# A change to a kernel

A Trainium2 kernel in raw Bass. Each change is traced through the code before it is run; then its result is given, and at the end why.

## The inputs

From the reference program:

~~~python
kernel_name = 'mk_macaron_d1_jaxref_r4_6a38c8'
~~~

The reference program's inputs, by name, type and shape:

~~~text
L0_attn_resid: float32 [2, 1024, 1024]
L0_attn_Wq: float32 [1024, 1024]
L0_attn_Wk: float32 [1024, 256]
L0_attn_Wv: float32 [1024, 256]
L0_attn_Wo: float32 [1024, 1024]
L0_ffn_gate_w: float32 [8, 1024]
L0_ffn_base_w: float32 [1024, 1024]
L0_ffn_base_b: float32 [1024]
L0_ffn_lora_A: float32 [8, 16, 1024]
L0_ffn_lora_B: float32 [8, 1024, 16]
~~~

## The kernel

This version passes the check below. Parts that the changes do not touch are left out, as marked.

~~~python
from contextlib import ExitStack
import numpy as np
import concourse.bass as bass
from concourse import mybir
F32 = mybir.dt.float32
F32R = mybir.dt.float32r
BF16 = mybir.dt.bfloat16
U32 = mybir.dt.uint32
ALU = mybir.AluOpType
ACT = mybir.ActivationFunctionType
P = 128
B, T, D = 2, 1024, 1024
N = B * T
KC = D // P
NT = N // P
HALF = 512
NH, NKV, DH = 32, 8, 32
G = NH // NKV
NG = B * NKV
# ... lines 20 to 32 left out
def ffn_weights(nc, ctx, name):
    def pair(n, shape):
        return [ctx.enter_context(nc.sbuf_tensor(f"{name}_{n}_{part}", shape, F32R)) for part in ("hi", "lo")]
# ... lines 36 to 39 left out
def ffn_stage(nc, name, x_src, x_dst, base_b, consts, ident, chunk_loaded, prep=None, attn=None):
    RAW = 3
    WARM = 16
    PIECE = KC * D // NT
    with ExitStack() as ctx:
        def sb(n, shape, dt):
            return ctx.enter_context(nc.sbuf_tensor(f"{name}_{n}", shape, dt))
        def sem(n):
            return ctx.enter_context(nc.semaphore(f"{name}_{n}"))
        fw = ffn_weights(nc, ctx, name)
        (wt_hi, wt_lo), (bt_hi, bt_lo) = fw["wt"], fw["bt"]
        if prep:
            early = prep["early"]
# ... lines 53 to 88 left out
        ps = attn["ps"] if attn else ctx.enter_context(nc.psum_tensor(f"{name}_ps", [P, 8, HALF], F32))
        hT_ps = ps[:, 0:2, :].rearrange("p a (c n) -> p (a c) n", n=P)
        PARTS = [slice(0, 400), slice(400, 800), slice(800, D)]
        def part_ps(part, par):
            return ps[:, 2 + part + (par if part == 2 else 0), 0:PARTS[part].stop - PARTS[part].start]
        def gl_ps(par, a, z):
            at = D - PARTS[2].start
# ... lines 96 to 115 left out
        if prep:
            copy_stored = sem("copy_stored")
            early_loaded = sem("early_loaded")
# ... lines 119 to 180 left out
        def _(sp):
# ... lines 182 to 212 left out
            def step(i, t, u, more):
                if attn and more >= 2 and not first_tile(t):
                    sp.wait_ge(wo_done, 2 * t + 2)
                    load_ctx(sp, t + 2, u % 2)
                if more >= 3:
                    s = (u + 3) % 4
                    sp.wait_ge(stored[s], (i + (u + 3) // 4) * 16 + (16 if s == 3 else 0))
                    load_x(sp, t + 3, s)
                if early_tile(t) is not None:
                    sp.wait_ge(stored[u], 16 + (16 if u == 3 else 0))
                    sp.dma_start(early[:, u, :], x_dst[u * P:(u + 1) * P, :]).then_inc(early_loaded, 16)
                if prep:
                    sp.wait_ge(wq_lo_done, 4 * i + (u + 1))
                    sp.dma_start(wq_raw[:, u % 2, :], prep["Wq"][bass.ds((2 * i + u // 2) * P, P), (u % 2) * PIECE:(u % 2 + 1) * PIECE]).then_inc(wq_loaded[u % 2], 16)
                    half = slice((u % 2) * P // 2, (u % 2 + 1) * P // 2)
                    sp.dma_start(prep["copy"]["wt"][bass.ds(2 * i + u // 2, 1), half, :].rearrange("c p n -> (c p) n"),
                                 prep["ffn_w"][bass.ds(2 * i + u // 2, 1), half, :].rearrange("c p n -> (c p) n")).then_inc(copy_stored, 16)
                sp.wait_ge(ffn_added, 3 * t + 6)
                sp.dma_start(x_dst[bass.ds(t * P, P), :], x_ring[:, u, :]).then_inc(stored[u], 16)
# ... lines 232 to 240 left out
        def _(pool):
# ... lines 242 to 255 left out
        def _(pe):
# ... lines 257 to 271 left out
            def turn_h(t):
# ... lines 273 to 277 left out
                for c in range(KC):
                    last = pe.transpose(hT_ps[:, c, :], h[:, c * P:(c + 1) * P], ident[:])
                last.then_inc(h_turned, 1)
            def base(t, par, part, landing=False):
# ... lines 282 to 289 left out
                for c in range(KC):
                    if landing:
                        pe.wait_ge(w_lo_done, c + 1)
                    last = split_products(pe, out, hT_hi[:, par, c, :], hT_lo[:, par, c, :],
# ... lines 294 to 296 left out
            def pair_chunk(t, c, parts):
                pe.wait_ge(hT_lo_done, t + 1)
                pe.wait_ge(w_lo_done, c + 1)
                for part in parts:
                    cols = slice(PARTS[part].start, WIDE if part == 2 else PARTS[part].stop)
                    last = split_products(pe, pair_ps[t][part], hT_hi[:, t, c, :], hT_lo[:, t, c, :],
# ... lines 303 to 316 left out
            def project(t, u, banks, added):
                par = u % 2
                pe.wait_ge(ctx_loaded[par], 32 * (t // 2) + 32)
                for half in range(2):
# ... lines 321 to 323 left out
                    for c in range(KC):
                        last = split_products(pe, banks[:, half, :], ctxT[par][:, 0, c, :], ctxT[par][:, 1, c, :],
# ... lines 326 to 368 left out
            def step(i, t, u, more):
                if more >= 1:
                    turn_h(t + 1)
                base(t, u % 2, 0)
                turn_low(t, more >= 1)
                if attn and more >= 2 and not first_tile(t):
                    project(t + 2, u + 2, wo_ps, 2 * t + 5)
                base(t, u % 2, 1)
                lora(t, u % 2)
                if more >= 1:
                    base(t + 1, (u + 1) % 2, 2)
            run_tiles(pe, step)
        @block.scalar
        def _(act):
# ... lines 383 to 442 left out
            def step(i, t, u, more):
                gap_exp(t)
                act.wait_ge(ffn_done, 3 * t + 1)
                if more >= 1:
                    high_hT(t + 1, (u + 1) % 2)
                high_lowT(t)
                if more >= 2:
                    deviation(t + 2)
                if early_tile(t) is not None:
                    act.wait_ge(early_step, 4 * u + 3)
                    act.activation(early_std[:], early_mv[:, 1:2], ACT.Sqrt, bias=eps[:, 0:1]).then_inc(early_std_ready, 1)
                if prep:
                    high_wq(i, u)
            run_tiles(act, step)
        @block.vector
        def _(dve):
# ... lines 459 to 532 left out
            def low_landed(c):
                dve.wait_ge(w_hi_done, c + 1)
                lo, hi, scale = (wt_lo[:, c, :], wt_hi[:, c, :], 0.5) if c < KC else (bt_lo[:], bt_hi[:], 2.0)
# ... lines 536 to 590 left out
            def step(i, t, u, more):
                routing(t, u % 2)
                if more >= 1:
                    low_hT(t + 1, (u + 1) % 2)
                low_lowT(t)
                if more >= 2:
                    if attn and not first_tile(t):
                        add_projection(i, t + 2, u + 2)
                    layer_norm(i, t + 2, u + 2)
                if early_tile(t) is not None:
                    early_norm(u)
                add_ffn(t, u)
            run_tiles(dve, step)
def qkv_stage(nc, x_src, wq, early, w, consts, ident, scr):
    NCH = T // HALF
    TC = HALF // P
    KV = NKV * DH
    WRAW = 4
    NO = KC + KV // P
    with ExitStack() as ctx:
        def sb(n, shape, dt):
            return ctx.enter_context(nc.sbuf_tensor(f"qkv_{n}", shape, dt))
        def sem(n):
            return ctx.enter_context(nc.semaphore(f"qkv_{n}"))
# ... lines 615 to 634 left out
        ps = ctx.enter_context(nc.psum_tensor("qkv_ps", [P, 8, HALF], F32))
# ... lines 636 to 670 left out
        def _(sp):
            def load_x(t, slot):
                sp.wait_ge(h_ready, t + 1)
                sp.dma_start(x_ring[:, slot, :], x_src[bass.ds(t * P, P), :]).then_inc(x_loaded[slot], 16)
# ... lines 675 to 686 left out
        def _(pe):
            pe.sem_inc(h_ready, 2 + TC)
            pe.sem_inc(ln_step, 4 * TC)
            pe.sem_inc(std_ready, TC)
            for loaded in x_loaded:
                pe.sem_inc(loaded, 16 * TC // 2)
            pe.sem_inc(cos_done, 4)
            pe.sem_inc(rope_done, 2)
            pe.sem_inc(lo_done, 2)
            pe.sem_inc(v_copied, 2)
            for first_free in (hT_lo_done, h_turned, v_done, ln_step):
                pe.sem_inc(first_free, 1)
            for first_free in out_stored + v_stored:
                pe.sem_inc(first_free, 16)
            def turn_h(b, t, first_tiles=False):
# ... lines 702 to 708 left out
                rows = early[:, t, :] if first_tiles else h
                for c in range(KC):
                    last = pe.transpose(hT_ps[:, c, :], rows[:, c * P:(c + 1) * P], ident[:])
                last.then_inc(h_turned, 1)
            for t in range(TC):
                turn_h(0, t, first_tiles=True)
            def step(b, ch, more):
                pe.wait_ge(hT_lo_done, b * (NCH * TC) + ((ch + 1) * TC + 1))
                for o in range(NO):
                    g = ch * NO + o
                    if o == KC:
                        pe.wait_ge(wkv_lo_done, KC)
                    pe.wait_ge(cos_done, b * (NCH * NO) + (g + 1))
                    wh, wl = (wq_hi, wq_lo) if o < KC else (wkv_hi, wkv_lo)
                    cols = slice((o % KC) * P, (o % KC + 1) * P)
                    for c in range(KC):
                        last = split_products(pe, ps[:, 2 + g % 4, :], wh[:, c, cols], wl[:, c, cols],
                                              hT_hi[:, ch, c, :], hT_lo[:, ch, c, :], c == 0, c == KC - 1)
                    last.then_inc(proj_done, 1)
                    if more and o % 2 == 1 and o // 2 < TC:
                        turn_h(b, (ch + 1) * TC + o // 2)
                for s in range(TC):
                    t = ch * TC + s
                    pe.wait_ge(v_copied, b * (NCH * TC) + (t + 1))
                    for c in range(KC):
                        tok = slice(s * P, (s + 1) * P)
                        last = split_products(pe, ps[:, 6 + t % 2, 0:KV], hT_hi[:, ch, c, tok], hT_lo[:, ch, c, tok],
                                              wkv_hi[:, c, KV:2 * KV], wkv_lo[:, c, KV:2 * KV], c == 0, c == KC - 1)
                    last.then_inc(v_done, 1)
            run_chunks(pe, step)
        @block.scalar
        def _(act):
# ... lines 741 to 743 left out
            def high_hT(b, t, early=False):
                tile = b * (NCH * TC) + t
                act.wait_ge(h_turned, tile + 2)
                act.activation(hT_hi[:, (t // TC) % NCH, :, (t % TC) * P:(t % TC + 1) * P],
                               turned_ps[t % 2 if early else 0], ACT.Copy).then_inc(hT_hi_done, 1)
            def high_out(b, g):
                act.wait_ge(rope_done, b * (NCH * NO) + (g + 3))
                act.wait_ge(out_stored[g % 2], b * (NCH * NO * 16) + (g // 2) * 32 + 16)
                act.activation(rope_hi[:, g % 2, :], rope[:, g % 2, :], ACT.Copy).then_inc(hi_done, 1)
            def store_out(b, g):
# ... lines 754 to 757 left out
                for part, buf in enumerate((rope_hi, rope_lo)):
                    q_group = scr[("q_hi", "q_lo")[part]][bass.ds(b * NKV + o % KC, 1), ch, :, :]
                    rows = q_group.rearrange("n r t -> (n r) t") if o < KC \
                        else k_rows[part][bass.ds(b * KV + (o - KC) * P, P), cols]
                    act.dma_start(rows, buf[:, g % 2, :].bitcast(F32)).then_inc(out_stored[g % 2], 16)
            def store_v(b, t):
                act.wait_ge(v_copied, b * (NCH * TC) + (t + 3))
                dst = scr["v"][bass.ds(b * NKV, NKV), t * P:(t + 1) * P, :].rearrange("n t d -> t n d")
                act.dma_start(dst, v_out[:, t % 2, :].rearrange("p (n d) -> p n d", d=DH)).then_inc(v_stored[t % 2], 16)
# ... lines 767 to 769 left out
            for j in range(KC):
                act.wait_ge(wkv_loaded[j % WRAW], 32 * (j // WRAW + 1))
                act.activation(wkv_hi[:, j, :], wkv_raw[:, j % WRAW, :], ACT.Copy).then_inc(wkv_hi_done, 1)
            def step(b, ch, more):
                act.wait_ge(v_done, b * (NCH * TC) + (ch * TC + 1))
                for o in range(NO):
                    g = ch * NO + o
                    if more and o % 2 == 0 and o // 2 < TC:
                        deviation(b, (ch + 1) * TC + o // 2)
                    if o >= 1:
                        high_out(b, g - 1)
                    if o >= 2:
                        store_out(b, g - 2)
                    if more and o % 2 == 1 and o // 2 < TC:
                        high_hT(b, (ch + 1) * TC + o // 2)
                for s in range(TC):
                    t = ch * TC + s
                    act.wait_ge(v_done, b * (NCH * TC) + (t + 2))
                    act.wait_ge(v_stored[t % 2], b * (NCH * TC * 8) + (t // 2) * 16 + 16)
                    act.activation(v_out[:, t % 2, :], ps[:, 6 + t % 2, 0:KV], ACT.Copy).then_inc(v_copied, 1)
                    if s == 0:
                        high_out(b, ch * NO + NO - 1)
                    elif s < 3:
                        store_out(b, ch * NO + NO - 3 + s)
                    store_v(b, t)
# ... lines 795 to 799 left out
        def _(pool):
# ... lines 801 to 820 left out
        def _(dve):
            def moments(b, t):
                dve.wait_ge(x_loaded[t % 2], b * (NCH * TC * 8) + 16 * (t // 2 + 1))
                dve.wait_ge(ln_step, 4 * (b * (NCH * TC) + t) + 1)
                for half in range(2):
                    dve.bn_stats(stats[:, half, :], x_ring[:, t % 2, half * HALF:(half + 1) * HALF]).then_inc(ln_step, 1)
# ... lines 827 to 829 left out
            def normalize(b, t):
                tile = b * (NCH * TC) + t
                dve.wait_ge(std_ready, tile + 1)
                dve.reciprocal(rstd[:], std[:]).then_inc(ln_step, 1)
# ... lines 834 to 836 left out
            def low_hT(b, t, early=False):
                hT_ps = turned_ps[t % 2 if early else 0]
                at = (slice(None), (t // TC) % NCH, slice(None), slice((t % TC) * P, (t % TC + 1) * P))
                dve.wait_ge(hT_hi_done, b * (NCH * TC) + (t + 1))
                dve.tensor_tensor(hT_lo[at], hT_ps, hT_hi[at].bitcast(F32), ALU.subtract).then_inc(hT_lo_done, 1)
# ... lines 842 to 849 left out
            def step(b, ch, more):
                cols = slice(ch * HALF, (ch + 1) * HALF)
                for o in range(NO):
                    g = ch * NO + o
                    bank = ps[:, 2 + g % 4, :]
                    if more and o % 2 == 0 and o // 2 < TC:
                        moments(b, (ch + 1) * TC + o // 2)
                        normalize(b, (ch + 1) * TC + o // 2)
                    dve.wait_ge(proj_done, b * (NCH * NO) + (g + 1))
                    wait_apart(dve, rope_done, b * (NCH * NO) + (g + 1), passed)
                    dve.stream_shuffle(rot[:, g % 2, :], bank, swap).then_inc(swapped, 1)
                    dve.wait_ge(lo_done, b * (NCH * NO) + (g + 1))
                    dve.tensor_tensor(rope[:, g % 2, :], bank, cos[:, cols], ALU.mult).then_inc(cos_done, 1)
                    if o >= 1:
                        rope_sum(b, g - 1)
                    if more and o % 2 == 1 and o // 2 < TC:
                        low_hT(b, (ch + 1) * TC + o // 2)
                rope_sum(b, ch * NO + NO - 1)
            run_chunks(dve, step)
def attention_stage(nc, consts, ident, scr, wo, wo_src, shared, ps):
    NQ = T // P
    QH = NQ // 2
    RING = 3
    SLOTS = 4
    BANKS = 3
    PROBS = 6
    AHEAD = 2
    KROWS = 3 * DH
    MASK = HALF + P
    ADDED = range(4, 8)
    ADDS = len(ADDED) - 1
    LOADS = 7 * 16
    PIECE = KC * D // NG
    ROW_LOADS = 2 * 16
    SHARED = 1
    SCALE = float(DH) ** -0.5
    with ExitStack() as ctx:
        def sb(n, shape, dt):
            return ctx.enter_context(nc.sbuf_tensor(f"at_{n}", shape, dt))
        def sem(n):
            return ctx.enter_context(nc.semaphore(f"at_{n}"))
        qs = [shared[:].rearrange("p t a c n -> p (t a c n)").rearrange("p (h g t) -> p h g t", h=2, g=G) if r == SHARED
              else sb(f"qs{r}", [P, 2, G, HALF], F32R) for r in range(RING)]
        ks = sb("ks", [KROWS + 2, RING, T], F32R)
        vs = sb("vs", [P, RING, NQ, DH], F32)
        ones = sb("ones", [P, DH], F32)
        probs = sb("probs", [P, PROBS, G, HALF], F32)
        row_max = sb("row_max", [P, 2, G, QH], F32)
        part_max = sb("part_max", [P, G, QH], F32)
        neg_hi = sb("neg_hi", [G * QH, 2, P], F32R)
        neg_lo = sb("neg_lo", [G * QH, 2, P], F32R)
        added = sb("added", [P, G, HALF], F32)
        score_mask = sb("score_mask", [P, MASK], F32)
        sumT = sb("sumT", [P, HALF // DH, DH], F32)
        recipT = sb("recipT", [P, HALF // DH, 1], F32)
        recip = sb("recip", [P, HALF], F32)
        ctxn = sb("ctxn", [P, 2, HALF], F32)
        ctx_hi = sb("ctx_hi", [P, 2, HALF], F32R)
        ctx_lo = sb("ctx_lo", [P, 2, HALF], F32R)
        wo_raw = sb("wo_raw", [P, PIECE], F32)
        slot_ps = [ps[:, b, :] for b in range(SLOTS)]
        score_ps = [ps[:, SLOTS + b, :] for b in range(BANKS)]
        ctx_ps = ps[:, 7, :]
        stacks_loaded = [sem(f"stacks_loaded{r}") for r in range(RING)]
# ... lines 914 to 916 left out
        early_loaded = sem("early_loaded")
        wo_loaded = sem("wo_loaded")
# ... lines 919 to 922 left out
        slot_read = sem("slot_read")
        neg_hi_done = sem("neg_hi_done")
# ... lines 925 to 933 left out
        mult_done = sem("mult_done")
        chi_done = sem("chi_done")
        clo_done = sem("clo_done")
        ctx_stored = [sem(f"ctx_stored{h}") for h in range(2)]
        units = [(half, j) for half in range(2) for j in range(QH * (half + 1))]
        NU = len(units)
        LAST = {QH - 1: 0, NU - 1: 1}
        LAST_OF = (QH - 1, NU - 1)
        APART = (range(QH), range(ADDED[-1] + 1, NU))
        def queries(u):
            half, j = units[u]
            return max(half * HALF, j * P), (half + 1) * HALF
        diagonal = [u for u in range(NU) if queries(u)[0] == units[u][1] * P]
# ... lines 947 to 1019 stand in the diff
                    sp.dma_start(shared[:, t, part, :, :].bitcast(F32), scr[name][t].rearrange("c p n -> p c n")).then_inc(ctx_loaded[t], 16)
            def store(n, half):
# ... lines 1022 to 1054 stand in the diff
            for loaded in ctx_loaded:
                sp.wait_ge(loaded, 32)
        @block.gpsimd
        def _(pool):
            pool.memset(ones[:], 1.0).then_inc(const_ready, 1)
            pool.memset(score_mask[:, 0:MASK - P], 0.0).then_inc(const_ready, 1)
            pool.sem_inc(clo_done, 2)
            pool.sem_inc(wo_lo_done, 1)
            def mask(n, u):
                tile = probs[:, u % PROBS, :, 0:P]
                wait_apart(pool, exp_done, NU * G * n + (G * (u + 1) + BANKS), passed)
                pool.affine_select(out=tile, in_=tile, compare_op=ALU.is_ge, fill=0.0, base=0,
                                   pattern=[[0, G], [1, P]], channel_multiplier=-1).then_inc(mask_done, 1)
            def divide(n, half):
# ... lines 1069 to 1073 left out
                pool.tensor_tensor(ctx_lo[:, half, :], ctxn[:, half, :], ctx_hi[:, half, :].bitcast(F32),
                                   ALU.subtract).then_inc(clo_done, 1)
            def add(n, u):
                pool.wait_ge(exp_done, NU * G * n + (G * (u + 1) + BANKS))
                if u == ADDED[1]:
                    pool.wait_ge(unit_done, NU * n + NU)
                    first = probs[:, ADDED[0] % PROBS, :, :]
                else:
                    pool.wait_ge(added_done, ADDS * n + (ADDS + u - ADDED[1]))
                    first = added[:]
                pool.tensor_tensor(added[:], first, probs[:, u % PROBS, :, :], ALU.add).then_inc(added_done, 1)
            def low_wo(n):
                pool.wait_ge(wo_hi_done, n + 1)
                pool.tensor_tensor(wo_piece(1, n), wo_raw[:], wo_piece(0, n).bitcast(F32),
# ... lines 1088 to 1103 stand in the diff
                    if u == 8:
# ... lines 1105 to 1111 stand in the diff
        @block.tensor
        def _(pe):
            for count, start in ((slot_read, SLOTS), (exp_done, BANKS), (unit_done, NU), (added_done, ADDS), (recipT_done, 1),
# ... lines 1115 to 1126 stand in the diff
                    return
                _, i, g, c = it
# ... lines 1129 to 1143 stand in the diff
                if u in diagonal:
                    pe.wait_ge(mask_done, len(diagonal) * n + (diagonal.index(u) + 1))
                else:
                    pe.wait_ge(exp_done, NU * G * n + (G * (u + 1) + BANKS))
# ... lines 1148 to 1160 stand in the diff
                        pe.matmul(out[g * DH:(g + 1) * DH, :], ones[:], added[:, g, :], start=True, stop=False)
                for u in APART[half]:
                    a, z = queries(u)
                    for g in range(G):
                        last = pe.matmul(out[g * DH:(g + 1) * DH, a - half * HALF:z - half * HALF], ones[:],
# ... lines 1166 to 1200 stand in the diff
                    last = split_products(pe, ps[:, 2 + half, :], shared[:, 0, 0, c, :], shared[:, 0, 1, c, :],
# ... lines 1202 to 1211 stand in the diff
                    v, earlier = (u - PROBS, 1) if u >= PROBS else (u - PROBS + NU, 0)
                    act.wait_ge(unit_done, NU * n + (NU * earlier + 1 + (v if v in ADDED else LAST_OF[units[v][0]])))
                    if v in ADDED:
                        act.wait_ge(added_done, ADDS * n + (ADDS * earlier + max(v - ADDED[0], 1)))
                act.wait_ge(scores_done, NU * G * n + (u * G + g + 1))
                act.activation(probs[:, u % PROBS, g, 0:z - a], score_ps[(u * G + g) % BANKS][:, 0:z - a], ACT.Exp,
                               scale=SCALE).then_inc(exp_done, 1)
            def copy_chunk(n, half):
                act.wait_ge(unit_done, NU * n + (NU + (QH, NU)[half]))
                act.wait_ge(clo_done, 2 * n + (half + 1))
                act.activation(ctxn[:, half, :], ctx_ps, ACT.Copy).then_inc(ctx_copied, 1)
            def high(n, half):
                act.wait_ge(mult_done, 2 * n + (half + 2))
                act.wait_ge(ctx_stored[half], 32 * n + 16)
                act.activation(ctx_hi[:, half, :], ctxn[:, half, :], ACT.Copy).then_inc(chi_done, 1)
# ... lines 1227 to 1262 stand in the diff
                                             neg_hi[:, it[1], :].bitcast(F32), ALU.mult, ALU.subtract).then_inc(slot_read, 1)
                    return
                if it[0] == "sum":
                    dve.wait_ge(recipT_done, 2 * n + (it[1] + 1))
                    wait_apart(dve, slot_filled, q + 1, passed)
                    dve.transpose(sumT[:].rearrange("p c n -> p (c n)"), slot_ps[slot]).then_inc(slot_read, 1)
                    return
                _, i, g, c = it
                keys = row_keys(i, c)
                src = slot_ps[slot][:, 0:keys]
                half, tile = i // QH, i % QH
                own = slice(tile, tile + 1)
                whole = c == half
                mask = score_mask[:, MASK - keys:MASK] if whole else score_mask[:, 0:keys]
                out = row_max[:, half, g, own] if whole else part_max[:, g, own]
                if c:
                    dve.wait_ge(slot_read, q + (SLOTS - G + 1))
# ... lines 1280 to 1305 stand in the diff
    raw = {k: ins[k] for k in ("ffn_w", "ffn_bt")}
    base_b = ins["L0_ffn_base_b"]
    attn_w = {k: ins["L0_attn_" + k] for k in ("Wk", "Wv")}
    x1 = nc.dram_tensor("x1", (N, D), F32).ap()
    scr = {k: nc.dram_tensor(f"scr_{k}", shape, dt).ap() for k, shape, dt in (
        ("q_hi", (NG, T // HALF, G * DH, HALF), F32), ("q_lo", (NG, T // HALF, G * DH, HALF), F32),
        ("k_hi", (NG, DH, T), F32), ("k_lo", (NG, DH, T), F32), ("v", (NG, T, DH), F32),
        ("ctx_hi", (NT, NKV, P, P), F32), ("ctx_lo", (NT, NKV, P, P), F32))}
    copy = {k: nc.dram_tensor(f"copy_{k}", shape, F32).ap() for k, shape in (("wt", (KC, P, WIDE)), ("bt", (P, D)))}
    whole = ExitStack()
    ident = whole.enter_context(nc.sbuf_tensor("ident", [P, P], F32))
    chunk_loaded = [whole.enter_context(nc.semaphore(f"chunk_loaded{c}")) for c in range(KC + 1)]
    with ExitStack() as ctx:
        wq = [ctx.enter_context(nc.sbuf_tensor(f"wq_{part}", [P, KC, D], F32R)) for part in ("hi", "lo")]
        early = ctx.enter_context(nc.sbuf_tensor("early", [P, 4, D], F32))
        ffn_stage(nc, "f1", x, x1, base_b, consts, ident, chunk_loaded, prep={"wq": wq, "early": early, "Wq": ins["L0_attn_Wq"], "copy": copy, **raw})
        qkv_stage(nc, x1, wq, early, attn_w, consts, ident, scr)
    with ExitStack() as ctx:
        wo = [ctx.enter_context(nc.sbuf_tensor(f"wo_{part}", [P, KC, D], F32R)) for part in ("hi", "lo")]
        shared = ctx.enter_context(nc.sbuf_tensor("shared", [P, 2, 2, KC, P], F32R))
        ps = ctx.enter_context(nc.psum_tensor("ps", [P, 8, HALF], F32))
        attention_stage(nc, consts, ident, scr, wo, ins["wo_rows"], shared, ps)
        ffn_stage(nc, "f2", x1, y, base_b, consts, ident, chunk_loaded,
                  attn={"wo": wo, "ctxT": shared, "ps": ps, "ffn_w": copy["wt"], "ffn_bt": copy["bt"],
                        "ctx_hi": scr["ctx_hi"], "ctx_lo": scr["ctx_lo"]})
    whole.close()
def shape_constants():
    f = np.float32
    idx = np.arange(0, DH, 2, dtype=f) / f(DH)
# ... lines 1335 to 1340 left out
    phase = f(2.0 * np.pi) * np.arange(T, dtype=f)[None, :] * freq[:, None]
    sign = np.concatenate([-np.ones(DH // 2, f), np.ones(DH // 2, f)])[:, None]
# ... lines 1343 to 1345 left out
    return {"identity": np.eye(P, dtype=f), "expert": np.tile(np.arange(E, dtype=f), (P, 1)),
            "rope_cos": np.tile(cos, (P // DH, 1)), "rope_sin": np.tile(sin, (P // DH, 1)),
            "score_mask": above}
def laid_out(inputs):
    ins = {k: np.asarray(a) for k, a in inputs.items()}
    base, gate, down, up = (ins.pop("L0_ffn_" + k) for k in ("base_w", "gate_w", "lora_A", "lora_B"))
    ins["ffn_w"] = np.concatenate([base, down.reshape(ER, D), gate], axis=0).T.reshape(KC, P, WIDE)
# ... lines 1353 to 1355 left out
def kernel(**inputs):
# ... lines 1357 to 1360 left out
    for group, named in ((ins, laid_out(inputs)), (consts, shape_constants())):
        for k, a in named.items():
# ... lines 1363 to 1369 left out
~~~

## The check

Each version is built for the chip and then run in the instruction-level simulator with its race detector on. The run must end, and the outputs must be finite and agree with the reference within bounds. A version can fail by a data race, a semaphore race, a deadlock, NaN or inf, wrong values, a read of memory that it has not written, or a refusal by the build. The simulator fills memory that was never written with NaN and refuses most reads of bytes that still belong to an earlier tile. The race detector takes semaphore waits and drains, with what follows from them, as order. Queue order serves between TensorE's matmuls and transposes, except in the row-tile case below; on another engine it does not order a compute instruction's write after an earlier compute instruction's read, whatever the distance. It also counts as data races, when nothing orders them, two engines on one PSUM bank and 32-partition quadrant, reads included; two matmuls from different row tiles of one tiling mode into one bank and quadrant; and two Pool instructions in which different Q7 cores both read or both write the same 16 partitions, the cores being counted from each operand's start partition. A wait on an engine's compute instruction covers its earlier compute instructions. Most reads of SBUF or PSUM bytes last written under another tensor's name are refused, padding included.

## Change 1, to the kernel above

~~~diff
--- before.py
+++ after.py
@@ -947,73 +947,82 @@
         rows = [("row", i, g, c) for i in range(NQ) for c in range(i // QH + 1) for g in range(G)]
         at_a = QH * G + G
         first = rows[:at_a] + [("turn", 0)] + rows[at_a:]
-        TURN_B = ("turn", 1)
+        TURN_A, TURN_B = ("turn", 0), ("turn", 1)
         def row_keys(i, c):
             return min(HALF, (i + 1) * P - c * HALF)
         weight = [row_keys(it[1], it[3]) + 800 if it[0] == "row" else 900 for it in first]
         room = [queries(u)[1] - queries(u)[0] + 1200 for u in range(NU)]
-        places = [[] for _ in range(NU)]
-        done, at = 0.0, 0
-        for it, wgt in zip(first, weight):
-            while at < NU - 1 and sum(room[:at + 1]) / sum(room) < (done + wgt / 2) / sum(weight):
-                at += 1
-            places[at].append(it)
-            done += wgt
-        assert len(places[0]) >= SLOTS
-        places[0].insert(SLOTS - 1, TURN_B)
-        for u, half in LAST.items():
-            places[u].append(("sum", half))
-        SEQ = len(first) + 3
-        assert SEQ % SLOTS == 0
-        PRE = len(first)
-        LAST_ITEMS = 3
-        def place_items(u, more):
-            if not more:
-                return {0: [(0, TURN_B)], LAST_OF[0]: [(1, ("sum", 0))], LAST_OF[1]: [(2, ("sum", 1))]}.get(u, [])
-            start = sum(len(pl) for pl in places[:u])
-            return [(start + x, it) for x, it in enumerate(places[u])]
-        def portions(u, items):
-            items = [(p, it) for p, it in items if it[0] != "sum"]
+        def spread(items, weights, spaces):
+            places = [[] for _ in spaces]
+            done, at = 0.0, 0
+            for it, wgt in zip(items, weights):
+                while at < len(spaces) - 1 and sum(spaces[:at + 1]) / sum(spaces) < (done + wgt / 2) / sum(weights):
+                    at += 1
+                places[at].append(it)
+                done += wgt
+            return places
+        def quarters(items):
             n = len(items)
             return [items[n * g // G:n * (g + 1) // G] for g in range(G)]
-        def position(item, more):
-            return next(p for u in range(NU) for p, it in place_items(u, more) if it == item)
-        def ahead(n, nm, u, more):
+        of = lambda m, items: [(m, it) for it in items]
+        OPEN = at_a + 4
+        BEFORE = [of(0, rows[:QH * G] + [TURN_A] + rows[QH * G:OPEN]),
+                  of(0, rows[OPEN + 20:]) + of(1, rows[:SLOTS]) + [(0, TURN_B)] + of(1, rows[SLOTS:SLOTS + 6])]
+        BETWEEN = [quarters(of(0, rows[OPEN:OPEN + 4])) + quarters(of(0, rows[OPEN + 4:OPEN + 8])),
+                   quarters(of(1, rows[SLOTS + 6:SLOTS + 11])) + quarters(of(1, rows[SLOTS + 11:at_a]))]
+        assert len(BEFORE[1]) > SLOTS
+        placed = {}
+        early = rows[OPEN + 8:OPEN + 20]
+        for u in range(QH):
+            placed[0, u] = of(0, early[3 * u:3 * u + 3])
+        for u, items in enumerate(spread([TURN_A] + rows[at_a:], weight[at_a:], room[QH:])):
+            placed[0, QH + u] = of(1, items)
+        for n in range(1, NG):
+            for u, items in enumerate(spread(first, weight, room)):
+                placed[n, u] = of(n + 1, items) if n + 1 < NG else []
+            placed[n, 0].insert(min(SLOTS - 1, len(placed[n, 0])), (n, TURN_B))
+        for n in range(NG):
+            for u, half in LAST.items():
+                placed[n, u].append((n, ("sum", half)))
+        number = {}
+        for n in range(NG):
+            for u in range(NU):
+                if n == 0 and u in (0, QH):
+                    for key in BEFORE[u // QH] + [key for part in BETWEEN[u // QH] for key in part]:
+                        number[key] = len(number)
+                for key in placed[n, u]:
+                    number[key] = len(number)
+        assert len(number) == NG * (len(first) + 3)
+        def portions(n, u):
+            return quarters([key for key in placed[n, u] if key[1][0] != "sum"])
+        def ahead(n, u):
             if u + AHEAD < NU:
-                return n, nm, u + AHEAD
-            return (n + 1, (nm + 1) % RING, u + AHEAD - NU) if more else None
+                return None if n == 0 and QH - AHEAD <= u < QH else (n, u + AHEAD)
+            return (n + 1, u + AHEAD - NU) if n + 1 < NG else None
         q_src = [scr[k].rearrange("n h (g d) t -> n d (h g) t", d=DH) for k in ("q_hi", "q_lo")]
         def wo_piece(part, n):
             return flat(wo[part])[:, bass.ds(n * PIECE, PIECE)]
-        def first_step_over(n):
-            return not isinstance(n, int) or n > 0
         block = ctx.enter_context(nc.Block())
-        def steps(step):
-            for n in range(NG):
-                step(n, n % RING, (n + 1) // RING, min(NG - 1 - n, 2))
+        def load_q(eng, n, heads, loaded):
+            for row, part in enumerate((0, 0, 1)):
+                dst = qs[n % RING][row * DH:(row + 1) * DH, :, :, :].rearrange("p h g t -> p (h g) t")
+                eng.dma_start(dst[:, heads, :].bitcast(F32), q_src[part][n][:, heads, :]).then_inc(loaded, 16)
+        def load_k(eng, n, keys, loaded):
+            for row, part in enumerate(("k_hi", "k_lo", "k_hi")):
+                eng.dma_start(ks[row * DH:(row + 1) * DH, n % RING, keys].bitcast(F32), scr[part][n][:, keys]).then_inc(loaded, 16)
         @block.sync
         def _(sp):
             sp.dma_start(score_mask[:, MASK - P:MASK], consts["score_mask"]).then_inc(const_loaded, 16)
-            def load_q(n, nm, heads, loaded):
-                for row, part in enumerate((0, 0, 1)):
-                    dst = qs[nm][row * DH:(row + 1) * DH, :, :, :].rearrange("p h g t -> p (h g) t")
-                    sp.dma_start(dst[:, heads, :].bitcast(F32),
-                                 q_src[part][bass.ds(n, 1), :, heads, :].rearrange("n d g t -> (n d) g t")).then_inc(loaded, 16)
-            def load_k(n, nm, loaded):
-                for row, part in enumerate(("k_hi", "k_lo", "k_hi")):
-                    sp.dma_start(ks[row * DH:(row + 1) * DH, nm, :].bitcast(F32),
-                                 scr[part][bass.ds(n, 1), :, :].rearrange("n d t -> (n d) t")).then_inc(loaded, 16)
-            def load_v(n, nm):
-                sp.dma_start(vs[:, nm, :, :],
-                             scr["v"][bass.ds(n, 1), :, :].rearrange("n (j p) d -> p (n j) d", p=P)).then_inc(stacks_loaded[nm], 16)
-            def load(n, nm):
-                load_q(n, nm, slice(0, 2 * G), stacks_loaded[nm])
-                load_k(n, nm, stacks_loaded[nm])
-                load_v(n, nm)
-            def load_rows(nm, half, q):
-                sp.wait_ge(slot_read, q + (SLOTS + 1))
+            def load_v(n):
+                sp.dma_start(vs[:, n % RING, :, :], scr["v"][n].rearrange("(j p) d -> p j d", p=P)).then_inc(stacks_loaded[n % RING], 16)
+            def load(n):
+                load_q(sp, n, slice(0, 2 * G), stacks_loaded[n % RING])
+                load_k(sp, n, slice(0, T), stacks_loaded[n % RING])
+                load_v(n)
+            def load_rows(n, half):
+                sp.wait_ge(slot_read, number[n, (TURN_A, TURN_B)[half]] + (SLOTS + 1))
                 for row, src in enumerate((neg_hi, neg_lo)):
-                    dst = qs[nm][KROWS + row:KROWS + row + 1, half, :, :].rearrange("p g t -> p (g t)")
+                    dst = qs[n % RING][KROWS + row:KROWS + row + 1, half, :, :].rearrange("p g t -> p (g t)")
                     sp.dma_start(dst.bitcast(F32), src[:, half, :].bitcast(F32)).then_inc(rows_loaded[half], 16)
             def load_ctx(t):
                 for part, name in enumerate(("ctx_hi", "ctx_lo")):
@@ -1022,33 +1031,32 @@
                 sp.wait_ge(clo_done, 2 * n + (half + 3))
                 b, kv = n // NKV, n % NKV
                 for buf, name in ((ctx_hi, "ctx_hi"), (ctx_lo, "ctx_lo")):
-                    dst = scr[name][bass.ds(b * NQ + half * QH, QH), bass.ds(kv, 1), :, :].rearrange("t k p n -> p (t k) n")
+                    dst = scr[name][b * NQ + half * QH:b * NQ + (half + 1) * QH, kv, :, :].rearrange("t p n -> p t n")
                     sp.dma_start(dst, buf[:, half, :].bitcast(F32).rearrange("p (t n) -> p t n", n=P)).then_inc(ctx_stored[half], 16)
-            load_k(0, 0, early_loaded)
-            load_q(0, 0, slice(0, G), early_loaded)
-            load_q(0, 0, slice(G, 2 * G), stacks_loaded[0])
-            load_v(0, 0)
-            load(1, 1)
-            load_rows(0, 0, at_a)
-            def step(n, nm, _, more):
-                load_rows(nm, 1, SEQ * n + (PRE + position(TURN_B, more)))
-                if more >= 2:
+            load_k(sp, 0, slice(0, HALF), early_loaded)
+            load_q(sp, 0, slice(G, 2 * G), stacks_loaded[0])
+            load_k(sp, 0, slice(HALF, T), stacks_loaded[0])
+            load_v(0)
+            load_rows(0, 0)
+            load(1)
+            for n in range(NG):
+                load_rows(n, 1)
+                if n + 2 < NG:
                     sp.wait_ge(unit_done, NU * n + NU)
-                    load(n + 2, (nm + 2) % RING)
+                    load(n + 2)
                 sp.wait_ge(wo_lo_done, n + 1)
-                sp.dma_start(wo_raw[:], wo_src[:, bass.ds(n * PIECE, PIECE)]).then_inc(wo_loaded, 16)
-                if not more:
+                sp.dma_start(wo_raw[:], wo_src[:, n * PIECE:(n + 1) * PIECE]).then_inc(wo_loaded, 16)
+                if n == NG - 1:
                     for half in range(2):
                         sp.wait_ge(ctx_stored[half], 32 * NKV + 16)
                     sp.wait_ge(unit_done, NU * (NG - 1) + NU)
                     load_ctx(0)
                     load_ctx(1)
-                if more:
-                    load_rows((nm + 1) % RING, 0, SEQ * n + (PRE + position(("turn", 0), more)))
-                if first_step_over(n):
+                else:
+                    load_rows(n + 1, 0)
+                if n:
                     store(n - 1, 1)
                 store(n, 0)
-            steps(step)
             store(NG - 1, 1)
             for half in range(2):
                 sp.wait_ge(ctx_stored[half], 32 * NG + 16)
@@ -1088,16 +1096,16 @@
                                    ALU.subtract).then_inc(wo_lo_done, 1)
             for u in range(AHEAD):
                 mask(0, u)
-            def step(n, nm, _, more):
+            for n in range(NG):
                 for u in range(NU):
-                    a = ahead(n, nm, u, more)
-                    if a and a[2] in diagonal:
-                        mask(a[0], a[2])
-                    if first_step_over(n) and u == 2:
+                    a = ahead(n, u)
+                    if a and a[1] in diagonal:
+                        mask(*a)
+                    if n and u == 2:
                         divide(n - 1, 1)
                     if u in (3, 4, 6):
                         add(n, (5, 6, None, 7)[u - 3])
-                    if first_step_over(n) and u == 8:
+                    if n and u == 8:
                         low(n - 1, 1)
                     if u == 9:
                         divide(n, 0)
@@ -1105,7 +1113,6 @@
                         low_wo(n)
                     if u == 11:
                         low(n, 0)
-            steps(step)
             divide(NG - 1, 1)
             low(NG - 1, 1)
             pool.wait_ge(wo_lo_done, NG + 1)
@@ -1115,12 +1122,15 @@
                                  (ctx_copied, 1), (recip_done, 1), (mult_done, 1), (rows_loaded[0], 16),
                                  (rows_loaded[1], 16), (ctx_stored[0], 16), (ctx_stored[1], 16)):
                 pe.sem_inc(count, start)
-            pe.sem_inc(stacks_loaded[0], 3 * 16)
+            pe.sem_inc(stacks_loaded[0], 16)
             pe.wait_ge(const_ready, 3)
             pe.wait_ge(const_loaded, 16)
-            def slot_item(it, nm, q, slot, all_read=False):
+            def slot_item(m, it, all_read=False):
+                q, nm = number[m, it], m % RING
+                if it == rows[0] and m:
+                    pe.wait_ge(stacks_loaded[nm], m // RING * LOADS + LOADS)
                 pe.wait_ge(slot_read, q + (SLOTS if all_read else 1))
-                out = slot_ps[slot]
+                out = slot_ps[q % SLOTS]
                 if it[0] == "turn":
                     pe.transpose(out[0:G * QH, 0:P], row_max[:, it[1], :, :].rearrange("p g q -> p (g q)"),
                                  ident[:]).then_inc(slot_filled, 1)
@@ -1129,15 +1139,16 @@
                 keys = row_keys(i, c)
                 pe.matmul(out[:, 0:keys], qs[nm][0:KROWS, i // QH, g, (i % QH) * P:(i % QH + 1) * P],
                           ks[0:KROWS, nm, c * HALF:c * HALF + keys], start=True, stop=True).then_inc(slot_filled, 1)
-            def scores(n, nm, u, g):
+            def scores(n, u, g):
                 half, j = units[u]
                 a, z = queries(u)
+                nm = n % RING
                 if j == 0 and g == 0:
                     pe.wait_ge(rows_loaded[half], ROW_LOADS * n + (ROW_LOADS + 16))
                 pe.wait_ge(exp_done, NU * G * n + (u * G + g + 1))
                 pe.matmul(score_ps[(u * G + g) % BANKS][:, 0:z - a], ks[:, nm, j * P:(j + 1) * P], qs[nm][0:KROWS + 2, half, g, a - half * HALF:z - half * HALF],
                           start=True, stop=True).then_inc(scores_done, 1)
-            def products(n, nm, u):
+            def products(n, u):
                 half, j = units[u]
                 a, z = queries(u)
                 at = slice(a - half * HALF, z - half * HALF)
@@ -1148,13 +1159,14 @@
                 if j == 0:
                     pe.wait_ge(ctx_copied, 2 * n + (half + 1))
                 for g in range(G):
-                    last = pe.matmul(ctx_ps[g * DH:(g + 1) * DH, at], vs[:, nm, j, :], probs[:, u % PROBS, g, 0:z - a],
+                    last = pe.matmul(ctx_ps[g * DH:(g + 1) * DH, at], vs[:, n % RING, j, :], probs[:, u % PROBS, g, 0:z - a],
                                      start=j == 0, stop=u in LAST)
                 last.then_inc(unit_done, 1)
-            def sums(n, half, q, slot):
+            def sums(n, half):
+                q = number[n, ("sum", half)]
                 pe.wait_ge(slot_read, q + 1)
                 pe.wait_ge(mask_done, len(diagonal) * n + (QH * (half + 1)))
-                out = slot_ps[slot]
+                out = slot_ps[q % SLOTS]
                 if half:
                     pe.wait_ge(added_done, ADDS * n + 2 * ADDS)
                     for g in range(G):
@@ -1166,35 +1178,31 @@
                                          probs[:, u % PROBS, g, 0:z - a], start=u == 0, stop=u in LAST)
                 last.then_inc(slot_filled, 1)
             pe.wait_ge(early_loaded, 6 * 16)
-            for q, it in enumerate(first):
-                if q == QH * G:
-                    pe.wait_ge(stacks_loaded[0], LOADS)
-                slot_item(it, 0, q, q % SLOTS)
-            for u in range(AHEAD):
-                for g in range(G):
-                    scores(0, 0, u, g)
-            def step(n, nm, turns, more):
+            for n in range(NG):
                 for u in range(NU):
-                    portion = portions(u, place_items(u, more))
-                    a = ahead(n, nm, u, more)
-                    def slot_items(g):
-                        for p, it in portion[g]:
-                            if it == first[0]:
-                                pe.wait_ge(stacks_loaded[(nm + 1) % RING], turns * LOADS + LOADS)
-                            slot_item(it, (nm + 1) % RING, SEQ * n + (PRE + p), (PRE + SEQ * nm + p) % SLOTS, not more)
-                    for g in range(G):
+                    if n == 0 and u in (0, QH):
+                        half = u // QH
+                        for m, it in BEFORE[half]:
+                            if (m, it) == (0, rows[QH * G]):
+                                pe.wait_ge(stacks_loaded[0], LOADS)
+                            slot_item(m, it, it == TURN_A)
+                        for x, items in enumerate(BETWEEN[half]):
+                            scores(0, u + x // G, x % G)
+                            for m, it in items:
+                                slot_item(m, it)
+                    a = ahead(n, u)
+                    for g, items in enumerate(portions(n, u)):
                         if a:
                             scores(*a, g)
-                        slot_items(g)
+                        for m, it in items:
+                            slot_item(m, it, n == NG - 1)
                     if u in LAST:
-                        p = position(("sum", LAST[u]), more)
-                        sums(n, LAST[u], SEQ * n + (PRE + p), (PRE + SEQ * nm + p) % SLOTS)
-                    products(n, nm, u)
-            steps(step)
+                        sums(n, LAST[u])
+                    products(n, u)
             pe.wait_ge(ctx_loaded[0], 32)
             pe.wait_ge(wo_lo_done, NG + 1)
             pe.wait_ge(exp_done, NU * G * NG + BANKS)
-            pe.wait_ge(slot_read, SEQ * (NG - 1) + (PRE + LAST_ITEMS + SLOTS))
+            pe.wait_ge(slot_read, len(number) + SLOTS)
             for half in range(2):
                 cols = slice(half * HALF, (half + 1) * HALF)
                 for c in range(KC):
@@ -1202,10 +1210,11 @@
                                           wo[0][:, c, cols], wo[1][:, c, cols], c == 0, c == KC - 1)
         @block.scalar
         def _(act):
-            def negative(n, half, q, slot):
+            def negative(n, half):
+                q = number[n, (TURN_A, TURN_B)[half]]
                 act.wait_ge(slot_filled, q + 1)
                 act.wait_ge(rows_loaded[half], ROW_LOADS * n + 16)
-                act.activation(neg_hi[:, half, :], slot_ps[slot][0:G * QH, 0:P], ACT.Copy, scale=-1.0).then_inc(neg_hi_done, 1)
+                act.activation(neg_hi[:, half, :], slot_ps[q % SLOTS][0:G * QH, 0:P], ACT.Copy, scale=-1.0).then_inc(neg_hi_done, 1)
             def exps(n, u, g):
                 a, z = queries(u)
                 if g == 0:
@@ -1227,36 +1236,38 @@
             def high_wo(n):
                 act.wait_ge(wo_loaded, 16 * n + 16)
                 act.activation(wo_piece(0, n), wo_raw[:], ACT.Copy).then_inc(wo_hi_done, 1)
-            negative(0, 0, at_a, at_a % SLOTS)
-            for u in range(AHEAD):
-                for g in range(G):
-                    exps(0, u, g)
-            def step(n, nm, _, more):
+            load_q(act, 0, slice(0, G), early_loaded)
+            for n in range(NG):
                 for u in range(NU):
-                    portion = portions(u, place_items(u, more))
-                    a = ahead(n, nm, u, more)
-                    for g in range(G):
+                    if n == 0 and u in (0, QH):
+                        negative(0, u // QH)
+                        for x in range(AHEAD):
+                            for g in range(G):
+                                exps(0, u + x, g)
+                    a = ahead(n, u)
+                    for g, items in enumerate(portions(n, u)):
                         if a:
-                            exps(a[0], a[2], g)
-                        for p, it in portion[g]:
+                            exps(*a, g)
+                        for m, it in items:
                             if it[0] == "turn":
-                                negative(n if it[1] else n + 1, it[1], SEQ * n + (PRE + p), (PRE + SEQ * nm + p) % SLOTS)
+                                negative(m, it[1])
                     if u in LAST:
                         copy_chunk(n, LAST[u])
-                    if first_step_over(n) and u == 5:
+                    if n and u == 5:
                         high(n - 1, 1)
                     if u == 7:
                         high_wo(n)
                     if u == 10:
                         high(n, 0)
-            steps(step)
             high(NG - 1, 1)
         @block.vector
         def _(dve):
             dve.memset(ks[KROWS:KROWS + 2, :, :].bitcast(F32), 1.0).then_inc(const_ready, 1)
             dve.wait_ge(const_loaded, 16)
             dve.wait_ge(const_ready, 3)
-            def slot_item(it, n, q, slot):
+            def slot_item(n, it):
+                q = number[n, it]
+                slot = q % SLOTS
                 if it[0] == "turn":
                     dve.wait_ge(neg_hi_done, 2 * n + (it[1] + 1))
                     dve.scalar_tensor_tensor(neg_lo[:, it[1], :], slot_ps[slot][0:G * QH, 0:P], -1.0,
@@ -1280,26 +1291,29 @@
                 wait_apart(dve, slot_filled, q + 1, passed)
                 dve.tensor_tensor_reduce(out=src, in0=src, in1=mask, scale=1.0, scalar=part_max[:, g, own] if c else -3.0e38,
                                          op0=ALU.add, op1=ALU.max, accum_out=out).then_inc(slot_read, 1)
-            def reciprocal(n, half, more):
+            def reciprocal(n, half):
                 chunk = 2 * n + (half + 1)
                 dve.wait_ge(recip_done, chunk)
-                dve.wait_ge(slot_read, SEQ * n + (PRE + position(("sum", half), more) + SLOTS + 1))
+                dve.wait_ge(slot_read, number[n, ("sum", half)] + (SLOTS + 1))
                 dve.reciprocal(recipT[:], sumT[:, :, 0:1]).then_inc(recipT_done, 1)
                 dve.wait_ge(mult_done, chunk)
                 wait_apart(dve, recipT_done, chunk + 1, passed)
                 dve.transpose(recip[:], recipT[:].broadcast_to([P, HALF // DH, DH])).then_inc(recip_done, 1)
-            for q, it in enumerate(first):
-                slot_item(it, 0, q, q % SLOTS)
-            def step(n, nm, _, more):
+            for n in range(NG):
                 for u in range(NU):
-                    for p, it in place_items(u, more):
-                        slot_item(it, n if it == TURN_B or it[0] == "sum" else n + 1, SEQ * n + (PRE + p), (PRE + SEQ * nm + p) % SLOTS)
-                    if first_step_over(n) and u == 1:
-                        reciprocal(n - 1, 1, 1)
+                    if n == 0 and u in (0, QH):
+                        for m, it in BEFORE[u // QH]:
+                            slot_item(m, it)
+                        for items in BETWEEN[u // QH]:
+                            for m, it in items:
+                                slot_item(m, it)
+                    for m, it in placed[n, u]:
+                        slot_item(m, it)
+                    if n and u == 1:
+                        reciprocal(n - 1, 1)
                     if u == 5:
-                        reciprocal(n, 0, more)
-            steps(step)
-            reciprocal(NG - 1, 1, 0)
+                        reciprocal(n, 0)
+            reciprocal(NG - 1, 1)
 def build(nc, ins, consts, out):
     x = ins["L0_attn_resid"].rearrange("b t d -> (b t) d")
     y = out.rearrange("b t d -> (b t) d")
~~~

### Trace

1. The diff, in order.
- Item planning: `places`, `place_items`, `SEQ` and `PRE` give way to `BEFORE`, `BETWEEN`, `placed` and `number`. They number items over slot banks 0 to 3 through `slot_filled` and `slot_read`.
- SP: `load_q` and `load_k` become shared helpers. Group 0's keys are split at HALF, its first-half queries move to ACT, and `load(1)` now follows `load_rows(0, 0)`.
- Stores: `ctx_hi`/`ctx_lo` get plain indices for the same rectangles.
- Pool: plain loop, `ahead` with new None cases.
- PE: initial `stacks_loaded[0]` increment goes from 48 to 16; items and scores are interleaved.
- ACT: `load_q(act, 0, slice(0, G), early_loaded)`, then `negative` and `exps` at u = 0 and 4 of group 0.
- DVE: the same item order, and `reciprocal` looks up `number`.

2. Item counts. `rows` holds 16 rows for i = 0..3 and 32 for i = 4..7, so 48; `at_a` is 20, `first` has 49 items and `OPEN` is 24. `BEFORE[0]` is 16 rows, TURN_A, rows 16..23. `BETWEEN[0]` is rows 24..31. `early` is rows 32..43, three per unit. `BEFORE[1]` is rows 44..47, group 1's rows 0..3, TURN_B of group 0, rows 4..9. `BETWEEN[1]` is rows 10..14 and 15..19. For u from 4 on, TURN_A of group 1 and rows 20..47 make 29 items against `weight[20:]`, also 29. Each group gets 48 rows, two turns and two sums: 52 per group, which is the assertion.

3. Do turns read finished rows? TURN_A of group 0 is number 16 and uses `all_read`, so it waits for `slot_read >= 20`: four initial plus items 0..15. TURN_B of group 0 waits for q + 1, which covers numbers up to q - 4; the last half-1 row, row 47, is q - 5. In a later group TURN_B follows three rows and the preceding sum, so again the last row is q - 5. The final group uses `all_read`. These orders hold.

4. Could group 1 overwrite `row_max` before group 0's turn reads it? Group 1's rows 0..9 write half 0, whose TURN_A was consumed long before. Its rows 16..19 write half 1 and come after DVE's TURN_B item, which waits for `neg_hi_done >= 2`; that ACT copy follows the PE transpose. For `part_max`, a c = 1 row waits q + 1, covering q - 4, and its c = 0 partner is at least four items earlier. Covered.

5. Can the interleave lock? In group 0 PE reaches `scores(0, 0, 0)` after 25 items and waits for `rows_loaded[0] >= 32`. SP supplies the 32 after item 16 is read by DVE, which needs ACT's `negative(0, 0)` only; ACT issues that before any exp. Eight scores match eight exps. At u = 2 and 3 `ahead` is None everywhere, and units 4 and 5 reappear at u = 4. TURN_B lies in `BEFORE[1]`; ACT reaches `negative(0, 1)` after `copy_chunk(0, 0)`, whose products PE has issued by then. SP already waits in `load_rows(0, 1)`.

6. Are masks lost by the None cases? Diagonal units are 0..3 and 8..11. Masks 0 and 1 come from the prologue, 2 and 3 from u = 0 and 1; units 4 and 5 need none. Pool's `add(0, 5)` at u = 3 waits for exps PE feeds at u = 4, while the next mask is issued only at u = 6; PE does not need that mask before then.

7. `early_loaded`. SP's `load_k` of the first 512 keys issues three DMAs, ACT's `load_q` three. Total 96, and `pe.wait_ge(early_loaded, 6 * 16)` needs all of them. Rows 0..15 read keys below 512 and queries of half 0 only. Both issuers may share the semaphore because the full total is demanded.

8. `stacks_loaded[0]`. Which increments can meet the PE wait? Old code: `load_q` for the second heads, three; `load_v`, one; plus `pe.sem_inc(stacks_loaded[0], 3 * 16)`. That is 64 + 48 = 112 = `LOADS`, so the wait required every DMA.
New code: `load_q(sp, 0, slice(G, 2 * G), ...)` gives 48, `load_k(sp, 0, slice(HALF, T), ...)` gives 48, `load_v(0)` gives 16. The DMAs alone are 112. `pe.sem_inc(stacks_loaded[0], 16)` remains, so the total is 128.
The wait is still `pe.wait_ge(stacks_loaded[0], LOADS)`, 112. It can pass with 16 + 96, any one of the seven DMAs unfinished.

9. Does queue order on SP make it the last one, or make it safe? The Trainium skill's page "DMA: Bandwidth & Descriptors" says completion is not FIFO per issuing engine, and that two DMAs sharing a semaphore can satisfy a wait before one has landed. So partial counts of all seven can combine to 96 too. The wait does not identify its increments.

10. Is another wait interposed before use? After it, `row 16` reads `qs` half 1, and row 20 on reads `ks[..., 512:]`. `products(0, 0)` reads `vs[:, 0, 0, :]`. PE's waits on `rows_loaded`, `exp_done` and `mask_done` come only after rows 16 to 23, and no other printed wait names `stacks_loaded[0]` until group 3.

11. Group 3. `m // RING * LOADS + LOADS` is 224. The semaphore stands at 128 before `load(3)` adds 112, to 240. Again 96 of the 112 suffice. Group 6 is off by 16 in the same way. `stacks_loaded[1]` and `[2]` have no initial increment and are exact: 112 for groups 1 and 2.

12. Remaining places. The ACT DMA is a plain HWDGE copy in F32 on both sides, legal there. The final `slot_read` wait is `len(number) + SLOTS`, all items plus the initial four. `reciprocal` waits for its sum's number + 5, exactly that item. The ctx store has the same four tiles and head.

13. Weighing. Numbering, banks and progress hold. The fault is the surplus 16 on `stacks_loaded[0]`: eight increments of 16, seven of which meet the first wait, with nothing ordering the DMA completions. It arises at the wait itself, on every schedule, whereas the unordered reads of `qs` or `ks` behind it form a data race only met later. The forecast is a semaphore race, with a data race on those loads as the near alternative.

Verdict before the run: it fails with a semaphore race (chance of passing: 5 in 100).

### Result

The version failed with a semaphore race.

~~~text
SemaphoreRace: PE (I-6734) waits for semaphore $180 at_stacks_loaded0 >= 112, which can be met by SP (I-5593) (incremented it to 32), SP (I-5594) (incremented it to 48), SP (I-5595) (incremented it to 64), SP (I-5596) (incremented it to 80), SP (I-5597) (incremented it to 96), SP (I-5598) (incremented it to 112) and also by SP (I-5594) (incremented it to 48), SP (I-5595) (incremented it to 64), SP (I-5596) (incremented it to 80), SP (I-5597) (incremented it to 96), SP (I-5598) (incremented it to 112), SP (I-5599) (incremented it to 128): on hardware the wait may pass after either.
~~~

## Why change 1 failed

Another version passed the same check. Against the failing version:

~~~diff
--- before.py
+++ after.py
@@ -1122,7 +1122,6 @@
                                  (ctx_copied, 1), (recip_done, 1), (mult_done, 1), (rows_loaded[0], 16),
                                  (rows_loaded[1], 16), (ctx_stored[0], 16), (ctx_stored[1], 16)):
                 pe.sem_inc(count, start)
-            pe.sem_inc(stacks_loaded[0], 16)
             pe.wait_ge(const_ready, 3)
             pe.wait_ge(const_loaded, 16)
             def slot_item(m, it, all_read=False):
~~~

The message reports a surplus increment on `stacks_loaded[0]`. The change moves the second half of the keys onto this semaphore. It now receives three DMAs from `load_q(sp, 0, slice(G, 2 * G), ...)`, three from `load_k(sp, 0, slice(HALF, T), ...)` and one from `load_v(0)`, so 7 × 16 = 112 = `LOADS`. Yet `pe.sem_inc(stacks_loaded[0], 16)` stays, so the total is 128. `pe.wait_ge(stacks_loaded[0], LOADS)` can therefore be met by 16 plus any six of the seven DMAs. The message names two such sets: I-5593 to I-5598, or I-5594 to I-5599.

The passing kernel was exact: `3 * 16` from PE plus four DMAs, 48 + 64 = 112, required every DMA.

The repair deletes the `sem_inc`. The wait then needs all seven DMAs, which cures the fault. Later waits such as group 3's 224 become exact as well.

The deciding rule is that an increment which a wait did not count, and which can stand in for one that it counted, must be ordered after the wait or after the increments that it counted; the message shows a wait where this does not hold. The Trainium skill's DMA page says completion is not FIFO per issuing engine and that only a DMA's full increment shows its data has landed. A chip could thus read queries or keys that have not arrived. That harm was not run.

The trace in hindsight. The forecast was right, and by the real cause: step 8 decided it with 16 + 112 = 128 against a wait for 112, and step 9 ruled out queue order as a cure. Two side steps contain false words. Step 4: "Its rows 16..19 write half 1"; these are the c = 0 rows of i = 4 and write `part_max`, while the first write to half 1 of `row_max` is row 20, also after TURN_B. Step 5: "waits for `rows_loaded[0] >= 32`"; the value is `ROW_LOADS * n + (ROW_LOADS + 16)` = 48, met by 16 initial plus 32 from two DMAs. Neither touches the finding. The pass of the repaired version settles the doubts on item order and progress for the simulator only.

To carry over. When a change moves DMAs onto a semaphore that has an initial `sem_inc`, add up every increment before each wait; if initial value plus all DMAs exceeds the threshold, and a surplus increment is ordered neither after the wait nor after the increments that it counts, the wait can pass with a load unfinished.
